# A change to a kernel

A Trainium2 kernel in raw Bass. Each change is traced through the code before it is run; then its result is given, and at the end why.

## The inputs

From the reference program:

~~~python
kernel_name = 'mk_adj_resnorm_d4_adj_r2_8c1f83'
~~~

The reference program's inputs, by name, type and shape:

~~~text
x: float32 [8, 1024, 128]
adj: float32 [8, 1024, 1024]
L0_gnn_Wq: float32 [128, 128]
L0_gnn_bq: float32 [128]
L0_gnn_Wk: float32 [128, 128]
L0_gnn_Wv: float32 [128, 128]
L0_gnn_bv: float32 [128]
L1_gnn_W: float32 [128, 128]
L1_gnn_b: float32 [128]
L2_gnn_W: float32 [128, 128]
L2_gnn_a: float32 [4, 64]
L3_gnn_B: float32 [128, 128]
~~~

## The kernel

This version passes the check below. Parts that the changes do not touch are left out, as marked.

~~~python
from contextlib import ExitStack
import concourse.bass as bass
from concourse import mybir
F32 = mybir.dt.float32
F16 = mybir.dt.float16
BF16 = mybir.dt.bfloat16
ALU = mybir.AluOpType
ACT = mybir.ActivationFunctionType
AX_X = mybir.AxisListType.X
RMAX = bass.bass_isa.ReduceOp.max
P = 128
EPS = 1e-5
# ... lines 13 to 16 left out
STEPS = 4
LOWEST = -3.0e38
TO_EIGHTS = 1.5 * 2.0 ** 26
class Graph:
    def __init__(self, base, turn=None):
        self.base, self.turn = base, turn
        self.parity = base % 2
    def before(self, n=1):
        return Graph(self.base - n, self.turn)
    def count(self, per, k=0):
        n = self.base * per + k
        return n if self.turn is None else self.turn * (2 * per) + n
    def count_own(self, per, k):
        n = (self.base // 2) * per + k
        return n if self.turn is None else self.turn * per + n
def gnn_kernel(nc, x, adj, Wq, bq, Wk, WvT, bv, W1T, b1, W2, a2, B3, out):
    NB, N, D = x.shape
    T = N // P
    H = a2.shape[0]
    DH = D // H
    SCALE = float(D) ** -0.5
    VW = 2 * DH + 2
    HW = DH + 1
    assert D == P and T == 8 and NB % 2 == 0
    x_v = x.rearrange("b (t p) d -> b p t d", p=P)
    adj_v = adj.rearrange("b (t p) m -> b p t m", p=P)
    out_v = out.rearrange("b (t p) d -> b p t d", p=P)
# ... lines 44 to 50 stand in the diff
    soft = [("st", g) for g in range(T)]
    between_scores = s_groups[5:] + at[4:] + [None]
    first_between = s_groups[5:] + at[0:5]
    softmax = [group for pair in zip(soft, between_scores) for group in pair if group]
    first_softmax = [group for pair in zip(soft, first_between) for group in pair]
    gat = [("mask", 0), ("mask", 1)] + [("c", g) for g in range(2 * H)]
# ... lines 57 to 67 stand in the diff
    assert len(ORDER["full"]) % SLOTS == 0
    SHIFT = {"first": -len(ORDER["first"]) % SLOTS, "full": 0, "last": 0}
    OLDER = ("x2T", "wh", "sj", "mask", "c", "out3")
    ctx = ExitStack()
    with ctx:
        def sb(name, shape, dt):
            return ctx.enter_context(nc.sbuf_tensor(name, shape, dt))
        def sem(name):
            return ctx.enter_context(nc.semaphore(name))
# ... lines 77 to 80 left out
        C_OF = [cmat[:, 0, :, :], cmat[:, 1, :, :], maskb[:, :, :], cmat[:, 0, :, :]]
        C_LAST = [cmat[:, 0, :, :], cmat[:, 1, :, :], adjTs[NB % 2][:, :, :], maskb[:, :, :]]
# ... lines 83 to 85 left out
        VALS = {"full": values_in(cmat[:, 1, :, :]), "last": values_in(adjs[NB % 2][:, :, :])}
# ... lines 87 to 92 left out
        x3 = sb("x3", [P, T, D], F32)
# ... lines 94 to 96 left out
        x2T = sb("x2T", [P, N], F32)
        agg1T, agg3T = qT, x2T
        vparts = sb("vparts", [P, T, H, 3, VW], BF16)
# ... lines 100 to 104 left out
        wh = sb("wh", [P, T, D + 2 * H], F32)
        sjrow = sb("sjrow", [P, 2, N], F32)
        steps = sb("steps", [P, STEPS, N], BF16)
# ... lines 108 to 117 left out
        wq_s = sb("wq_s", [P, D], F32)
        wk_s = sb("wk_s", [P, D], F32)
        wqk = sb("wqk", [P, D], F32)
# ... lines 121 to 123 left out
        wext = sb("wext", [P, D + 2 * H], F32)
        bv_s = sb("bv_s", [P, D], F32)
        b1_s = sb("b1_s", [P, D], F32)
        bqcol = sb("bqcol", [P, 2], F32)
# ... lines 128 to 141 left out
        steepsi = sb("steepsi", [P, T, H], F32)
        minussi = sb("minussi", [P, T, H], F32)
# ... lines 144 to 149 left out
        Z = ctx.enter_context(nc.psum_tensor("Z", [P, 2, 512], F32))
        qk_in = sem("qk_in")
# ... lines 152 to 159 left out
        dve_init = sem("dve_init")
        pool_init = sem("pool_init")
        act_init = sem("act_init")
        wqk_full = sem("wqk_full")
        full = {n: sem(f"{n}_full") for n in
                ("xT", "q", "v", "at", "s", "st", "agg1", "out1", "x2T", "wh", "sj", "mask", "c", "agg3", "out3")}
        read = {n: sem(f"{n}_read") for n in full if n != "out3"}
# ... lines 167 to 177 left out
        sj_in = [sem("sj_in0"), sem("sj_in1")]
# ... lines 179 to 192 left out
        minussi_made = sem("minussi_made")
# ... lines 194 to 196 left out
        vals_made = sem("vals_made")
        high_made = sem("high_made")
# ... lines 199 to 204 stand in the diff
        last_num = sem("last_num")
        rgat_made = sem("rgat_made")
# ... lines 207 to 214 left out
            return slot_[:, :, :].rearrange("p b (a c) -> p (b a) c", a=2)
        def whole(slot_):
# ... lines 217 to 222 stand in the diff
            with engine.Fori(0, NB // 2 - 2) as turn:
                step("full", Graph(2, turn))
                step("full", Graph(3, turn))
            step("full", Graph(NB - 2))
            step("full", Graph(NB - 1))
            step("last", Graph(NB))
        @block.sync
        def _(sp):
            def load(dst, src, loaded):
                sp.dma_start(dst, src).then_inc(loaded, 16)
            def on_all_partitions(row, n):
                return row.rearrange("(a d) -> a d", a=1).broadcast_to([P, n])
            load(x0[:, :, :], x_v[0], x_in)
            load(wq_s[:, :], Wq, qk_in)
            load(wk_s[:, :], Wk, qk_in)
            load(bqcol[:, 0:1], bq.rearrange("(p a) -> p a", a=1), qk_in)
            load(wv_s[:, :], WvT, wv_in)
            load(bv_s[:, :], on_all_partitions(bv, D), bv_in)
            load(wext[:, 0:D], W2, heads_in)
            load(csum[:, 0, :, :].rearrange("p t c -> p (t c)")[:, 0:2 * D],
                 a2.rearrange("(a h) c -> a (h c)", a=1).broadcast_to([P, 2 * D]), heads_in)
# ... lines 244 to 246 left out
            def number(g):
                return g.base if g.turn is None else g.turn * 2 + g.base
            def spread_sj(o):
                sp.wait_ge(read["sj"], o.count(1, 1))
# ... lines 251 to 257 stand in the diff
                sp.dma_start(sjrow[:, h % 2, :], sj_dram[h:h + 1, :].broadcast_to([P, N])).then_inc(sj_in[h % 2], 16)
            def store(g):
                for k in range(2):
                    ts = slice(4 * k, 4 * k + 4)
                    sp.wait_ge(normed[3], g.count(2, k + 1))
                    sp.dma_start(out_v[number(g)][:, ts, :], x3[:, ts, :]).then_inc(stored, 16)
            def step(kind, g):
# ... lines 265 to 276 stand in the diff
            program(sp, step)
            store(Graph(NB - 1))
            sp.wait_ge(stored, 32 * NB)
        @block.gpsimd
        def _(pool):
            def load_adj(g):
                n = g.base if g.turn is None else g.turn * 2 + g.base
# ... lines 284 to 294 stand in the diff
            pool.memset(vv[:, :, D:D + 1], 1.0).then_inc(pool_init, 1)
            pool.wait_ge(pool_init, 3)
            pool.wait_ge(bv_in, 16)
            def bias_x0(g):
                pool.wait_ge(full["xT"], g.count(1, 1))
                pool.tensor_tensor(x0[:, :, :], x0[:, :, :], bv_s[:, :].unsqueeze(1).broadcast_to([P, T, D]),
# ... lines 301 to 322 left out
            def norm_apply(layer, g, xn, k):
                ts = slice(4 * k, 4 * k + 4)
                pool.tensor_tensor(xn[:, ts, :], xn[:, ts, :], meanvar[:, layer, ts, 0:1].broadcast_to([P, 4, D]),
                                   ALU.subtract).then_inc(centred, 1)
                pool.wait_ge(centred, g.count(2, k + 1))
                pool.tensor_tensor(xn[:, ts, :], xn[:, ts, :], rstd[:, layer, ts].unsqueeze(2).broadcast_to([P, 4, D]),
                                   ALU.mult).then_inc(normed[layer], 1)
# ... lines 330 to 333 left out
            def values_of(kind, o, n):
                vals, hs = VALS[kind], PIECES[kind][n]
                if n == 0:
                    pool.wait_ge(ex_made, o.count(1, 1))
                    pool.nop(nofuse=True)
                    for m in range(2):
                        pool.tensor_copy(vals[:, :, :, m * HW + DH], ex[:, m, :, :]).then_inc(vals_made, 1)
                heads = wh[:, :, 0:D].rearrange("p t (h d) -> p t h d", h=H)
                for m in range(2):
                    at = m * HW
                    pool.tensor_tensor(vals[:, :, hs, at:at + DH], heads[:, :, hs, :],
                                       ex[:, m, :, hs].unsqueeze(3).broadcast_to([P, T, hs.stop - hs.start, DH]),
                                       ALU.mult).then_inc(vals_made, 1)
# ... lines 347 to 353 stand in the diff
                pieces = len(PIECES[kind])
# ... lines 355 to 365 stand in the diff
                    pool.wait_ge(read["c"], o.count(2 * H, 2 * h + 2))
                    if h == 0:
                        pool.wait_ge(read["mask"], o.count(2, 2))
# ... lines 369 to 372 left out
                    f = [ex[:, 2 + n, :, h].unsqueeze(2).broadcast_to([P, T, HW]) for n in range(2)]
                    pool.tensor_tensor(num[:, :, :], msum[:, :, h * HW:(h + 1) * HW], cs[:, :, HW:VW], ALU.subtract)\
# ... lines 375 to 380 left out
            def add_diagonal(g):
                pool.wait_ge(full["agg1"], g.count(2, 2))
# ... lines 383 to 386 left out
            def step(kind, g):
# ... lines 388 to 395 left out
                if kind != "first":
# ... lines 397 to 399 left out
                    if o.turn is not None or o.base < NB - 2:
                        pool.wait_ge(full["c"], o.count(2 * H, 2 * H))
                        load_adj(Graph(o.base + 2, o.turn))
                if kind != "last":
                    degree_of(g)
                if kind != "first":
                    for k in range(2):
                        pool.wait_ge(split3, o.count(10, 5 * k + 1))
                        norm_apply(2, o, x3, k)
                if kind != "last":
                    for k in range(2):
                        rstd_of(1, g, [k])
            program(pool, step)
# ... lines 413 to 422 stand in the diff
                    act.wait_ge(degrees, g.count(3))
                for t in range(T):
                    if t >= STEPS:
                        act.wait_ge(rowsums, g.count(T, t - STEPS + 1))
                    act.activation(steps[:, t % STEPS, :], adjs[g.parity][:, t, :], ACT.Copy,
                                   accum_out=rowacc[:, t:t + 1]).then_inc(rowsums, 1)
            def take(kind, g, name, k, dst, src):
                act.wait_ge(full[name], g.count(PER[name], k + 1))
                return act.activation(dst, src, ACT.Copy)
            def make_maskb(g, tiles):
                for t in tiles:
                    if t == 0:
                        act.wait_ge(full["st"], g.count(T))
                        if g.turn is not None or g.base > 1:
                            act.wait_ge(full["c"], g.before().count(2 * H, -2))
                    if t % 4 == 0:
                        act.wait_ge(adj_in[g.parity][t // 4], g.count_own(16, 16))
                    act.activation(maskb[:, t, :], adjs[g.parity][:, t, :], ACT.Copy, bias=-NEG, scale=NEG)\
                        .then_inc(maskb_made, 1)
            def take_sums(name, g, dst, halves=range(2)):
                for c in halves:
                    act.wait_ge(full[name], g.count(2, c + 1))
                    act.activation(dst[:, c * 512:(c + 1) * 512], Z[:, c, :], ACT.Copy).then_inc(read[name], 1)
            def take_group(kind, g, name, k):
                o = g.before()
                src = slot(kind, name, k)
# ... lines 449 to 454 stand in the diff
                    take(kind, g, name, k, vv[:, :, 0:D], by_tile(src)).then_inc(read[name], 1)
                elif name == "at":
                    take(kind, g, name, k, adjTs[g.parity][:, k, :], whole(src)).then_inc(read[name], 1)
                elif name == "x2T":
                    take(kind, o, name, k, x2T[:, :], whole(src)).then_inc(read[name], 1)
                elif name == "wh":
                    take(kind, o, name, k, wh[:, 4 * k:4 * k + 4, :], quarters(src)[:, :, 0:D + 2 * H])\
                        .then_inc(read[name], 1)
                elif name == "sj":
                    take(kind, o, name, k, sjT, whole(src)[0:H, :]).then_inc(read[name], 1)
            def factors(o):
                act.wait_ge(exin_made, o.count(5, 5))
                act.activation(ex[:, :, :, :], exin[:, :, :, :], ACT.Exp).then_inc(ex_made, 1)
            def step_tile(kind, o, n):
                h, t = STEP_TILES[kind][n]
# ... lines 470 to 478 stand in the diff
                if g.turn is not None or g.base > 0 or n >= 2:
                    act.wait_ge(probs_used, g.count(T, n - 1))
                act.activation(probs[:, n % 2, :, :], slot(kind, "st", n)[:, :, :], ACT.Exp).then_inc(read["st"], 1)
            def step(kind, g):
                o = g.before()
                for name, k in {"first": first_opening, "full": opening, "last": heads_last}[kind]:
# ... lines 485 to 488 left out
                else:
                    for n in range(T):
                        exp_tile(kind, g, n)
                        if kind == "first":
                            take_group(kind, g, *first_between[n])
                        elif n < T - 1:
# ... lines 495 to 501 left out
                    if kind == "first":
                        for k in range(5, T):
                            take_group(kind, g, "at", k)
                if kind != "first":
                    for n in range(made, len(STEP_TILES[kind])):
# ... lines 507 to 516 stand in the diff
            program(act, step)
        @block.vector
        def _(dve):
            dve.wait_ge(ident_made, 2)
            dve.tensor_copy(ident16[:, :], identf[:, :]).then_inc(dve_init, 1)
            def project_heads():
                dve.wait_ge(heads_in, 32)
                heads = wext[:, 0:D].rearrange("p (h d) -> p h d", h=H)
                for n in range(2):
                    dve.tensor_tensor(rest[:, n * D:(n + 1) * D].rearrange("p (h d) -> p h d", h=H), heads,
                                      abc[:, :, n, :], ALU.mult).then_inc(dve_init, 1)
                for n in range(2):
                    dve.wait_ge(dve_init, 2 + n)
                    dve.tensor_reduce(wext[:, D + n * H:D + (n + 1) * H],
                                      rest[:, n * D:(n + 1) * D].rearrange("p (h d) -> p h d", h=H), AX_X, ALU.add)\
                        .then_inc(dve_init, 1)
                dve.wait_ge(dve_init, 5)
# ... lines 534 to 539 left out
            def guards(kind, g, tiles):
                for n in range(tiles.start, tiles.stop + 2):
                    if n < tiles.stop:
                        row_maximum(kind, g, n)
                    if tiles.start < n <= tiles.stop:
                        t = n - 1
                        dve.wait_ge(read["s"], g.count(T, t + 1))
# ... lines 547 to 553 left out
            def row_maximum(kind, g, t):
# ... lines 555 to 558 left out
                dve.tensor_tensor_reduce(out=s, in0=s, in1=maskb[:, t, :], scale=1.0, scalar=LOWEST,
                                         op0=ALU.add, op1=ALU.max, accum_out=smax[:, t:t + 1]).then_inc(read["s"], 1)
            def guard_heads(o):
                si = wh[:, :, D:D + H]
                sj = wh[:, :, D + H:D + 2 * H]
                m = mall[:, :].unsqueeze(1).broadcast_to([P, T, H])
                dve.wait_ge(read["wh"], o.count(2, 2))
                dve.tensor_reduce(mloc[:, :], si.rearrange("p t h -> p h t"), AX_X, ALU.max).then_inc(mloc_made, 1)
                dve.tensor_scalar(steepsi[:, :, :], si, STEEP, None, ALU.mult)
                dve.tensor_scalar(minussi[:, :, :], si, -1.0, None, ALU.mult).then_inc(minussi_made, 1)
                dve.wait_ge(mall_made, o.count(1, 1))
                dve.tensor_tensor(exin[:, 0, :, :], si, m, ALU.subtract).then_inc(exin_made, 1)
                dve.tensor_tensor(wsj[:, :, :], sj, m, ALU.add).then_inc(exin_made, 1)
# ... lines 572 to 578 left out
            def take_part(kind, o, n, part):
                hs = PIECES[kind][n]
# ... lines 581 to 587 stand in the diff
                c_of = (C_OF if kind == "full" else C_LAST)[h]
                if kind == "full":
                    if h == 1:
                        dve.wait_ge(low_made, o.count(NP, NP))
                    elif h == 2 and (o.turn is not None or o.base < NB - 1):
                        dve.wait_ge(full["st"], o.count(T, 2 * T))
                    elif h == 3:
                        dve.wait_ge(full["c"], o.count(2 * H, 2))
                for t in tiles:
                    if (h, t) in STEP_TILES[kind]:
                        n = STEP_TILES[kind].index((h, t))
                        dve.wait_ge(step_made, o.count(H * T, n + 1))
# ... lines 600 to 609 stand in the diff
                dve.wait_ge(probs_used, g.count(T, 4 * k + 4))
                dve.reciprocal(rden[:, 4 * k:4 * k + 4], zq[:, :, D]).then_inc(rden_made, 1)
                dve.wait_ge(rden_made, g.count(2, k + 1))
                if k == 0:
                    dve.wait_ge(x0_biased, g.count(1, 1))
                for j in range(4):
                    t = 4 * k + j
                    ins = dve.scalar_tensor_tensor(x1[:, t, :], zq[:, j, 0:D], rden[:, t:t + 1], x0[:, t, :],
                                                   ALU.mult, ALU.add)
                ins.then_inc(y_made[0], 1)
            def norm_stats(layer, g, xn, k):
                dve.wait_ge(y_made[layer], g.count(2, k + 1))
                for t in range(4 * k, 4 * k + 4):
                    ins = dve.bn_stats(stats[:, t, :], xn[:, t, :])
                ins.then_inc(stats_made[layer], 1)
                dve.wait_ge(stats_made[layer], g.count(2, k + 1))
                dve.nop(nofuse=True)
                for t in range(4 * k, 4 * k + 4):
                    ins = dve.bn_aggr(meanvar[:, layer, t, :], stats[:, t, :])
                ins.then_inc(meanvar_made[layer], 1)
            def norm_apply(layer, g, xn, k):
                dve.wait_ge(rstd_made[layer], g.count(2, k + 1))
                for t in range(4 * k, 4 * k + 4):
                    ins = dve.tensor_scalar(xn[:, t, :], xn[:, t, :], meanvar[:, layer, t, 0:1], rstd[:, layer, t:t + 1],
                                            ALU.subtract, ALU.mult)
                ins.then_inc(normed[layer], 1)
            def split_half(parts, k, src, done, g, per, at):
# ... lines 637 to 640 left out
                dve.tensor_tensor(left, src, parts[:, 0, ts, :], ALU.subtract).then_inc(done, 1)
# ... lines 642 to 644 left out
                dve.tensor_tensor(parts[:, 2, ts, :], left, parts[:, 1, ts, :], ALU.subtract).then_inc(done, 1)
# ... lines 646 to 660 left out
            def sums_of_masks(kind, o, k):
                dve.wait_ge(full["mask"], o.count(2, k + 1))
                if k == 0 and kind != "last":
                    dve.wait_ge(probs_used, o.count(T, 2 * T))
                dve.tensor_copy(msum[:, 4 * k:4 * k + 4, :], quarters(slot(kind, "mask", k))[:, :, 0:H * HW])\
                    .then_inc(read["mask"], 1)
            def sums_of_head(kind, o, h, k):
# ... lines 668 to 672 left out
                dve.tensor_reduce(csum[:, h % 2, 4 * k:4 * k + 4, :], src, AX_X, ALU.add).then_inc(read["c"], 1)
            def combine_last_head(kind, o, k):
                h, ts = H - 1, slice(4 * k, 4 * k + 4)
                sums = quarters(slot(kind, "c", 2 * h + k))
                if k == 0:
                    dve.wait_ge(read["mask"], o.count(2, 2))
# ... lines 679 to 683 left out
                dve.tensor_tensor(num2[:, ts, :], sums[:, :, 0:HW], f[0], ALU.mult).then_inc(read["c"], 1)
# ... lines 685 to 687 left out
                dve.wait_ge(read["c"], o.count(2 * H, 2 * h + k + 1))
# ... lines 689 to 706 left out
            def layer1_out(kind, g, k):
# ... lines 708 to 710 left out
                if k == 0:
                    dve.wait_ge(degrees, g.count(3, 3))
                    if kind == "first":
# ... lines 714 to 717 left out
                ins.then_inc(read["out1"], 1)
                dve.wait_ge(read["out1"], g.count(2, k + 1))
# ... lines 720 to 722 left out
            def layer3_out(kind, o, k):
                s = by_tile(slot(kind, "out3", k))
                dve.wait_ge(full["out3"], o.count(2, k + 1))
                dve.wait_ge(normed[2], o.count(2, k + 1))
                for j in range(4):
                    t = 4 * k + j
# ... lines 729 to 765 stand in the diff
                sums_of_head(kind, o, 2, 1)
                head_out(o, 1)
                head_out(o, 2)
                for k in range(2):
                    combine_last_head(kind, o, k)
                    head_out(o, 3, slice(4 * k, 4 * k + 4))
                    norm_stats(2, o, x3, k)
                split_x3(o, 0)
                split_x3(o, 1)
            def step(kind, g):
                o = g.before()
                if kind == "last":
# ... lines 778 to 780 left out
                    for k in range(2):
                        layer3_out(kind, o, k)
                        norm_stats(3, o, x3, k)
                    norm_apply(3, o, x3, 0)
                    norm_apply(3, o, x3, 1)
                    return
                dve.wait_ge(read["xT"], g.count(1, 1))
# ... lines 788 to 790 left out
                dve.wait_ge(read["q"], g.count(1, 1))
# ... lines 792 to 818 left out
                if kind == "full":
                    mins(kind, o, 0, range(7, T))
                    mins(kind, o, 1)
                norm_apply(0, g, x1, 0)
                context(g, 1)
                norm_stats(0, g, x1, 1)
                if kind == "full":
                    sums_of_masks(kind, o, 0)
                    mins(kind, o, 2)
                    sums_of_masks(kind, o, 1)
                norm_apply(0, g, x1, 1)
# ... lines 830 to 833 left out
                if kind == "full":
                    sums_of_head(kind, o, 0, 1)
                    mins(kind, o, 3, range(0, 4))
                    sums_of_head(kind, o, 1, 0)
                    mins(kind, o, 3, range(4, T))
                    sums_of_head(kind, o, 1, 1)
                    last_heads(kind, o)
# ... lines 841 to 861 stand in the diff
                    (was, j), of = ORDER[kind][n - SLOTS], g
                elif kind == "first":
                    return slot(kind, name, k)
                elif g.turn is None and g.base == 1:
                    (was, j), of = ORDER["first"][n - SLOTS], g.before()
                else:
                    (was, j), of = ORDER["full"][n - SLOTS], g.before()
                if was in OLDER:
                    of = of.before()
                if was == "out3":
                    pe.wait_ge(y_made[3], of.count(2, j + 1))
                else:
                    pe.wait_ge(read[was], of.count(PER[was], j + 1))
                return slot(kind, name, k)
            def transposes(kind, g, h, name, src):
                s = whole(claim(kind, h, name, 0))
# ... lines 878 to 880 left out
            def project(kind, g, name):
                if name == "xT":
# ... lines 883 to 888 stand in the diff
                        last = pe.matmul(s[:, c, :], wqk[:, :], xT[:, c * 512:(c + 1) * 512], start=True, stop=True)
                    last.then_inc(full["q"], 1)
                else:
                    s = by_tile(claim(kind, g, "v", 0))
                    if kind == "first":
                        pe.wait_ge(wv_in, 16)
                    for t in range(T):
                        last = pe.matmul(s[:, t, :], xT[:, t * P:(t + 1) * P], wv_s[:, :], start=True, stop=True)
                    last.then_inc(full["v"], 1)
# ... lines 898 to 903 stand in the diff
                    last = pe.matmul(s[:, t, :], adjs[g.parity][:, t, m * P:(m + 1) * P], ident16[:, :],
                                     start=True, stop=True)
# ... lines 906 to 915 left out
            def head_inputs(kind, g, name, k):
                o = g.before()
                if name == "x2T":
                    pe.wait_ge(normed[1], o.count(2, 2))
                    transposes(kind, o, g, "x2T", x2)
                elif name == "wh":
                    s = quarters(claim(kind, g, "wh", k))
                    pe.wait_ge(read["x2T"], o.count(1, 1))
                    for j in range(4):
                        t = 4 * k + j
# ... lines 926 to 931 stand in the diff
                        last = pe.matmul(s[0:H, c, :], wext[:, D + H:D + 2 * H], x2T[:, c * 512:(c + 1) * 512],
                                         start=True, stop=True)
                    last.then_inc(full["sj"], 1)
            def scores(kind, g, n):
                c = n // 4
# ... lines 937 to 942 stand in the diff
                        pe.matmul(s[:, j, q * P:(q + 1) * P], maskb[:, 4 * c + q, kt * P:(kt + 1) * P],
                                  ident16[:, :], start=q == 0, stop=False, skip_group_check=True)
# ... lines 945 to 955 stand in the diff
                        pe.wait_ge(read["agg1"], g.count(1))
                elif n == 4:
                    pe.wait_ge(y_made[0], g.count(2, 1))
                pe.wait_ge(read["st"], g.count(T, n + 1))
                for j in range(2):
                    kt = 2 * (n % 4) + j
                    for q in range(4):
                        last = pe.matmul(zq[:, q, 0:D + 1], probs[:, n % 2, j, q * P:(q + 1) * P], vv[:, kt, :],
                                         start=kt == 0 and q % 2 == 0, stop=kt == T - 1, skip_group_check=True)
                last.then_inc(probs_used, 1)
            def mask_sums(kind, g, k):
# ... lines 967 to 973 stand in the diff
                        for part in range(3):
                            last = pe.matmul(s[:, j, 0:H * HW], adjs[o.parity][:, t, jt * P:(jt + 1) * P],
                                             vparts[:, t, :, part, HW:VW], start=t == 0 and part == 0,
                                             stop=t == T - 1 and part == 2)
                last.then_inc(full["mask"], 1)
            def head_sums(kind, g, n):
                o = g.before()
                h = n // 2
                c_of = (C_OF if kind == "full" else C_LAST)[h]
                s = quarters(claim(kind, g, "c", n))
                for j in range(4):
                    jt = 4 * (n % 2) + j
# ... lines 986 to 992 stand in the diff
                            last = pe.matmul(s[:, j, 0:3 * VW], c_tile, vparts[:, t, h, :, :], start=t == 0, stop=t == T - 1)
                        else:
                            for part in range(3):
                                last = pe.matmul(s[:, j, 0:VW], c_tile, vparts[:, t, h, part, :],
                                                 start=t == 0 and part == 0, stop=t == T - 1 and part == 2)
                last.then_inc(full["c"], 1)
            def aggregate(kind, g, of, agg, out, parts, mat, second_half, aggT, weights, inside=None):
                for c in range(2):
                    for t in range(T):
                        if c == 0 and t == 4:
                            pe.wait_ge(*second_half)
                        for part in range(3):
                            last = pe.matmul(Z[:, c, :], parts[:, part, t, :], mat[:, t, c * 512:(c + 1) * 512],
                                             start=t == 0 and part == 0, stop=t == T - 1 and part == 2)
# ... lines 1007 to 1011 left out
            def times_weights(kind, g, of, agg, out, aggT, weights, k):
                s = by_tile(claim(kind, g, out, k))
                pe.wait_ge(read[agg], of.count(2, k + 1))
# ... lines 1015 to 1018 left out
            def layer1(kind, g):
                pe.wait_ge(split1, g.count(8, 4))
                pe.wait_ge(y_made[0], g.count(2, 2))
                pe.wait_ge(read["at"], g.count(T, T))
                aggregate(kind, g, g, "agg1", "out1", parts1, adjTs[g.parity], (split1, g.count(8, 8)), agg1T, w1_s)
            def finish_layer1(kind, g):
                times_weights(kind, g, g, "agg1", "out1", agg1T, w1_s, 1)
            def layer3(kind, g):
# ... lines 1027 to 1032 stand in the diff
            def step(kind, g):
                for name, k in {"first": first_opening, "full": opening, "last": heads_last}[kind]:
                    group(kind, g, name, k)
                if kind != "last":
                    between = between_scores if kind == "full" else first_between
                    for n in range(T):
                        scores(kind, g, n)
# ... lines 1040 to 1047 stand in the diff
                    pe.wait_ge(late_in, 48)
                else:
                    for name, k in ORDER[kind]:
                        if name == "mask":
                            mask_sums(kind, g, k)
                        elif name == "c":
# ... lines 1054 to 1056 left out
                if kind == "first":
                    finish_layer1(kind, g)
                    pe.wait_ge(dve_init, 5)
                else:
                    layer3(kind, g)
            def group(kind, g, name, k):
                if name in ("xT", "q", "v"):
                    project(kind, g, name)
                elif name == "at":
# ... lines 1066 to 1096 left out
~~~

## The check

Each version is built for the chip and then run in the instruction-level simulator with its race detector on. The run must end, and the outputs must be finite and agree with the reference within bounds. A version can fail by a data race, a semaphore race, a deadlock, NaN or inf, wrong values, a read of memory that it has not written, or a refusal by the build. The simulator fills memory that was never written with NaN and refuses most reads of bytes that still belong to an earlier tile.

## Change 1, to the kernel above

~~~diff
--- before.py
+++ after.py
@@ -44,7 +44,7 @@
     sj_dram = nc.dram_tensor("sj_rows", (H, N), F32).ap()
     at, s_groups = [("at", m) for m in range(T)], [("s", t) for t in range(T)]
     heads_up = [("x2T", 0), ("wh", 0), ("wh", 1), ("sj", 0)]
-    heads_last = [("x2T", 0), ("sj", 0), ("wh", 0), ("wh", 1)]
+    heads_last = [("x2T", 0), ("wh", 0), ("wh", 1), ("sj", 0)]
     opening = [("xT", 0), at[0], at[1], ("q", 0), at[2], ("v", 0), s_groups[0], heads_up[0], s_groups[1], at[3],
                s_groups[2], heads_up[1], s_groups[3], heads_up[2], heads_up[3], s_groups[4]]
     first_opening = [("xT", 0), ("q", 0), ("v", 0)] + s_groups[:5]
@@ -57,11 +57,14 @@
     ORDER = {
         "first": first_opening + first_softmax + at[5:] + [("out1", 0), ("out1", 1)],
         "full": opening + softmax + gat + [("out1", 0), ("out1", 1), ("out3", 0), ("out3", 1)],
-        "last": heads_last + gat[2:6] + gat[:2] + gat[6:] + [("out3", 0), ("out3", 1)],
+        "last": heads_last + gat[2:4] + gat[:2] + gat[4:] + [("out3", 0), ("out3", 1)],
     }
     every_tile = [(h, t) for h in range(H) for t in range(T)]
     STEP_TILES = {"full": every_tile, "last": [(h, t) for h, t in every_tile if t % 4 != 3]}
+    ROWS = {"full": [0, 1, 2, 3], "last": [1, 2, 3]}
+    assert H == 4
     NP = 2
+    SPLIT_BY_DVE = {"full": 0, "last": 1}
     PACE = [0, 2, 2, 3, 3, 2, 2, 3]
     PIECES = {"full": [slice(0, H // 2), slice(H // 2, H)], "last": [slice(h, h + 1) for h in range(H)]}
     SLOTS = 3
@@ -199,6 +202,8 @@
         rest_made = sem("rest_made")
         middle_made = sem("middle_made")
         low_made = sem("low_made")
+        first_split = sem("first_split")
+        sjb_full = sem("sjb_full")
         step_made = sem("step_made")
         c_made = sem("c_made")
         num_made = sem("num_made")
@@ -217,6 +222,10 @@
             return slot_[:, :, :].rearrange("p b c -> p (b c)")
         def by_tile(slot_):
             return whole(slot_).rearrange("p (t c) -> p t c", c=P)
+        def rows_in(kind, o, h):
+            return o.count(32, 16 * sum(1 for row in ROWS[kind] if row % 2 == h % 2 and row <= h))
+        def row_of(kind, h):
+            return whole(Z) if kind == "last" and h == 0 else sjrow[:, h % 2, :]
         def program(engine, step):
             step("first", Graph(0))
             step("full", Graph(1))
@@ -251,7 +260,7 @@
                 sp.dma_start(sj_dram, sjT).then_inc(sj_kept, 16)
                 sp.wait_ge(sj_kept, o.count(16, 16))
             def fetch_sj(kind, o, h):
-                if h >= 2:
+                if h >= 2 and h - 2 in ROWS[kind]:
                     sp.wait_ge(step_made, o.count(H * T, sum(1 for tile in STEP_TILES[kind] if tile[0] < h - 1)))
                     if kind == "last":
                         sp.wait_ge(c_made, o.count(H * T, (h - 1) * T))
@@ -265,12 +274,12 @@
                 o = g.before()
                 if kind != "first":
                     spread_sj(o)
-                    fetch_sj(kind, o, 0)
-                    fetch_sj(kind, o, 1)
-                    if g.turn is not None or g.base > 1:
-                        store(o.before())
-                    fetch_sj(kind, o, 2)
-                    fetch_sj(kind, o, 3)
+                    for h in ROWS[kind]:
+                        if kind == "full" and h == 2 and (g.turn is not None or g.base > 1):
+                            store(o.before())
+                        fetch_sj(kind, o, h)
+                if kind == "last":
+                    store(o.before())
                 if kind != "last" and (g.turn is not None or g.base < NB - 1):
                     sp.wait_ge(y_made[0], g.count(2, 2))
                     sp.dma_start(x0[:, :, :], x_v[number(Graph(g.base + 1, g.turn))]).then_inc(x_in, 16)
@@ -284,11 +293,11 @@
                 for k in range(2):
                     ts = slice(4 * k, 4 * k + 4)
                     pool.dma_start(adjs[g.parity][:, ts, :], adj_v[n][:, ts, :]).then_inc(adj_in[g.parity][k], 16)
-            load_adj(Graph(0))
             pool.memset(identf[:, :], 0.0).then_inc(ident_made, 1)
             pool.wait_ge(ident_made, 1)
             pool.affine_select(out=identf[:, :], in_=identf[:, :], compare_op=ALU.not_equal, fill=1.0,
                                base=0, pattern=[[-1, P]], channel_multiplier=1).then_inc(ident_made, 1)
+            load_adj(Graph(0))
             load_adj(Graph(1))
             pool.memset(powers[:, :, 0], -0.5).then_inc(pool_init, 1)
             pool.memset(powers[:, :, 1], -1.0).then_inc(pool_init, 1)
@@ -347,7 +356,7 @@
             def take_off(kind, o, n, minus, into, part_made, made):
                 hs = PIECES[kind][n]
                 v = VALS[kind][:, :, hs, :]
-                pool.wait_ge(part_made, o.count(NP, n + 1))
+                pool.wait_ge(part_made, o.count(NP, n + 1 - SPLIT_BY_DVE[kind]))
                 pool.tensor_tensor(v if into is None else vparts[:, :, hs, into, :], v, vparts[:, :, hs, minus, :],
                                    ALU.subtract).then_inc(made, 1)
             def split_values(kind, o):
@@ -355,11 +364,11 @@
                 for n in range(pieces + 2):
                     if n < pieces:
                         values_of(kind, o, n)
-                    if 1 <= n < pieces + 1:
+                    if 1 + SPLIT_BY_DVE[kind] <= n < pieces + 1:
                         take_off(kind, o, n - 1, 0, None, high_made, rest_made)
                     if n == (1 if kind == "full" else pieces + 1) and (o.turn is not None or o.base > 0):
                         rstd_of(3, o.before())
-                    if n >= 2:
+                    if n >= 2 + SPLIT_BY_DVE[kind]:
                         take_off(kind, o, n - 2, 1, 2, middle_made, low_made)
             def combine_heads(o):
                 for h in range(H - 1):
@@ -413,10 +422,11 @@
             rstd_of(3, Graph(NB - 1))
         @block.scalar
         def _(act):
-            act.wait_ge(wqk_full, 1)
-            act.activation(wqk[:, :], Z[:, 0, 0:D], ACT.Copy)
-            act.activation(bqcol[:, 1:2], Z[:, 1, 0:1], ACT.Copy, scale=SCALE).then_inc(act_init, 1)
-            act.wait_ge(act_init, 1)
+            def take_query_weights():
+                act.wait_ge(wqk_full, 1)
+                act.activation(wqk[:, :], Z[:, 0, 0:D], ACT.Copy)
+                act.activation(bqcol[:, 1:2], Z[:, 1, 0:1], ACT.Copy, scale=SCALE).then_inc(act_init, 1)
+                act.wait_ge(act_init, 1)
             def sum_rows(g):
                 if g.turn is not None or g.base > 0:
                     act.wait_ge(c_made, g.count(H * T))
@@ -449,6 +459,8 @@
                 if name == "xT":
                     take(kind, g, name, k, xT[:, :], whole(src)).then_inc(read[name], 1)
                 elif name == "q":
+                    if kind == "first":
+                        take_query_weights()
                     act.wait_ge(full["q"], g.count(1, 1))
                     act.activation(qT[:, :], whole(src), ACT.Identity, bias=bqcol[:, 1:2], scale=SCALE).then_inc(read["q"], 1)
                 elif name == "v":
@@ -470,9 +482,11 @@
                 if n >= STEPS:
                     was_h, was_t = STEP_TILES[kind][n - STEPS]
                     act.wait_ge(c_made, o.count(H * T, was_h * T + was_t + 1))
-                if t == 0:
-                    act.wait_ge(sj_in[h % 2], o.count(32, 16 * (h // 2) + 16))
-                act.activation(steps[:, n % STEPS, :], sjrow[:, h % 2, :], ACT.Relu, bias=steepsi[:, t, h:h + 1],
+                if t == 0 and h in ROWS[kind]:
+                    act.wait_ge(sj_in[h % 2], rows_in(kind, o, h))
+                elif t == 0:
+                    act.wait_ge(sjb_full, 1)
+                act.activation(steps[:, n % STEPS, :], row_of(kind, h), ACT.Relu, bias=steepsi[:, t, h:h + 1],
                                scale=STEEP).then_inc(step_made, 1)
             def exp_tile(kind, g, n):
                 act.wait_ge(full["st"], g.count(T, n + 1))
@@ -507,10 +521,14 @@
                         step_tile(kind, o, n)
                 if kind != "last":
                     sum_rows(g)
-                    take_sums("agg1", g, agg1T)
-                more = kind != "last" and (g.turn is not None or g.base < NB - 1)
+                    if kind == "first":
+                        for c in range(2):
+                            make_maskb(Graph(1), range(4 * c, 4 * c + 4))
+                            take_sums("agg1", g, agg1T, [c])
+                    else:
+                        take_sums("agg1", g, agg1T)
                 for c in range(2):
-                    if more:
+                    if kind == "full" and (g.turn is not None or g.base < NB - 1):
                         make_maskb(Graph(g.base + 1, g.turn), range(4 * c, 4 * c + 4))
                     if kind != "first":
                         take_sums("agg3", o, agg3T, [c])
@@ -581,7 +599,7 @@
                 if part == 0:
                     dve.wait_ge(vals_made, o.count(2 + 2 * NP, 2 * n + 4))
                 else:
-                    dve.wait_ge(rest_made, o.count(NP, n + 1))
+                    dve.wait_ge(rest_made, o.count(NP, n + 1 - SPLIT_BY_DVE[kind]))
                 dve.tensor_copy(vparts[:, :, hs, part, :], VALS[kind][:, :, hs, :])\
                     .then_inc((high_made, middle_made)[part], 1)
             def mins(kind, o, h, tiles=range(T)):
@@ -600,10 +618,12 @@
                         dve.tensor_tensor(c_of[:, t, :], steps[:, n % STEPS, :], adjs[o.parity][:, t, :], ALU.min)\
                             .then_inc(c_made, 1)
                     else:
-                        dve.wait_ge(sj_in[h % 2], o.count(32, 16 * (h // 2) + 16))
-                        if h == 0:
+                        if h in ROWS[kind]:
+                            dve.wait_ge(sj_in[h % 2], rows_in(kind, o, h))
+                        else:
+                            dve.wait_ge(sjb_full, 1)
                             dve.wait_ge(minussi_made, o.count(1, 1))
-                        dve.scalar_tensor_tensor(c_of[:, t, :], sjrow[:, h % 2, :], minussi[:, t, h:h + 1],
+                        dve.scalar_tensor_tensor(c_of[:, t, :], row_of(kind, h), minussi[:, t, h:h + 1],
                                                  adjs[o.parity][:, t, :], ALU.is_ge, ALU.mult).then_inc(c_made, 1)
             def context(g, k):
                 zq = quarters(Z)
@@ -729,37 +749,45 @@
                     ins = dve.scalar_tensor_tensor(x3[:, t, :], s[:, j, :], dcol[o.parity][:, t:t + 1], x3[:, t, :],
                                                    ALU.mult, ALU.add)
                 ins.then_inc(y_made[3], 1)
-            def finish_layer3(g):
-                norm_stats(3, g, x3, 0)
-                norm_stats(3, g, x3, 1)
-                norm_apply(3, g, x3, 0)
-                norm_apply(3, g, x3, 1)
+            def split_first_piece(o):
+                v = VALS["last"][:, :, 0, :]
+                part = [vparts[:, :, 0, n, :] for n in range(3)]
+                dve.wait_ge(vals_made, o.count(2 + 2 * NP, 4))
+                dve.tensor_copy(part[0], v).then_inc(first_split, 1)
+                dve.wait_ge(first_split, 1)
+                dve.tensor_tensor(v, v, part[0], ALU.subtract).then_inc(first_split, 1)
+                dve.wait_ge(first_split, 2)
+                dve.tensor_copy(part[1], v).then_inc(first_split, 1)
+                dve.wait_ge(first_split, 3)
+                dve.tensor_tensor(part[2], v, part[1], ALU.subtract).then_inc(first_split, 1)
             def layer2_of_last(o):
                 kind = "last"
-                mins(kind, o, 0, range(0, 2))
-                take_part(kind, o, 0, 0)
-                mins(kind, o, 0, range(2, 4))
+                mins(kind, o, 0, range(0, 3))
+                split_first_piece(o)
+                mins(kind, o, 0, range(3, 6))
                 take_part(kind, o, 1, 0)
-                take_part(kind, o, 0, 1)
-                mins(kind, o, 0, range(4, T))
+                mins(kind, o, 0, range(6, T))
                 take_part(kind, o, 2, 0)
                 take_part(kind, o, 1, 1)
-                mins(kind, o, 1, range(0, 4))
+                mins(kind, o, 1, range(0, 2))
                 take_part(kind, o, 3, 0)
                 take_part(kind, o, 2, 1)
-                mins(kind, o, 1, range(4, T))
+                mins(kind, o, 1, range(2, 5))
                 take_part(kind, o, 3, 1)
-                finish_layer3(o.before())
+                mins(kind, o, 1, range(5, T))
                 sums_of_head(kind, o, 0, 0)
                 sums_of_head(kind, o, 0, 1)
-                mins(kind, o, 2, range(0, 4))
+                norm_stats(3, o.before(), x3, 0)
+                norm_stats(3, o.before(), x3, 1)
+                mins(kind, o, 2)
+                sums_of_masks(kind, o, 0)
+                norm_apply(3, o.before(), x3, 0)
+                norm_apply(3, o.before(), x3, 1)
+                mins(kind, o, 3, range(0, 4))
+                sums_of_masks(kind, o, 1)
                 sums_of_head(kind, o, 1, 0)
-                mins(kind, o, 2, range(4, T))
+                mins(kind, o, 3, range(4, T))
                 sums_of_head(kind, o, 1, 1)
-                mins(kind, o, 3, range(0, 4))
-                sums_of_masks(kind, o, 0)
-                mins(kind, o, 3, range(4, T))
-                sums_of_masks(kind, o, 1)
             def last_heads(kind, o):
                 head_out(o, 0)
                 sums_of_head(kind, o, 2, 0)
@@ -841,21 +869,24 @@
                 for k in range(2):
                     layer1_out(kind, g, k)
                     norm_stats(1, g, x2, k)
-                if kind == "full":
+                final = g.turn is None and g.base == NB - 1
+                if kind == "full" and not final:
                     layer3_out(kind, o, 0)
                     layer3_out(kind, o, 1)
                 norm_apply(1, g, x2, 0)
                 norm_apply(1, g, x2, 1)
+                if final:
+                    layer3_out(kind, o, 0)
+                    layer3_out(kind, o, 1)
             program(dve, step)
         @block.tensor
         def _(pe):
             pe.wait_ge(ident_made, 2)
-            pe.wait_ge(qk_in, 48)
-            pe.matmul(Z[:, 0, 0:D], wq_s[:, :], wk_s[:, :], start=True, stop=True)
-            pe.matmul(Z[:, 1, 0:1], wk_s[:, :], bqcol[:, 0:1], start=True, stop=True).then_inc(wqk_full, 1)
-            pe.wait_ge(act_init, 1)
-            pe.wait_ge(dve_init, 1)
-            pe.wait_ge(pool_init, 3)
+            def query_weights():
+                pe.wait_ge(qk_in, 48)
+                pe.matmul(Z[:, 0, 0:D], wq_s[:, :], wk_s[:, :], start=True, stop=True)
+                pe.matmul(Z[:, 1, 0:1], wk_s[:, :], bqcol[:, 0:1], start=True, stop=True).then_inc(wqk_full, 1)
+                pe.wait_ge(act_init, 1)
             def claim(kind, g, name, k):
                 n = ORDER[kind].index((name, k))
                 if n >= SLOTS:
@@ -883,6 +914,8 @@
                     pe.wait_ge(x_in, g.count(16, 16))
                     transposes(kind, g, g, "xT", x0)
                 elif name == "q":
+                    if kind == "first":
+                        query_weights()
                     s = claim(kind, g, "q", 0)
                     pe.wait_ge(read["xT"], g.count(1, 1))
                     for c in range(2):
@@ -898,6 +931,8 @@
             def transpose_adj(kind, g, m):
                 s = by_tile(claim(kind, g, "at", m))
                 if m == 0:
+                    if kind == "first":
+                        pe.wait_ge(dve_init, 1)
                     for half in adj_in[g.parity]:
                         pe.wait_ge(half, g.count_own(16, 16))
                 for t in range(T):
@@ -926,6 +961,12 @@
                         last = pe.matmul(s[:, j, 0:D + 2 * H], x2T[:, t * P:(t + 1) * P], wext[:, :], start=True, stop=True)
                     last.then_inc(full["wh"], 1)
                 else:
+                    if kind == "last":
+                        pe.wait_ge(read["agg3"], o.count(2))
+                        for c in range(2):
+                            last = pe.matmul(Z[:, c, :], wext[:, D + H:D + H + 1].broadcast_to([P, P]),
+                                             x2T[:, c * 512:(c + 1) * 512], start=True, stop=True)
+                        last.then_inc(sjb_full, 1)
                     s = claim(kind, g, "sj", 0)
                     pe.wait_ge(read["x2T"], o.count(1, 1))
                     for c in range(2):
@@ -937,6 +978,8 @@
                 s = claim(kind, g, "st", n)
                 for j in range(2):
                     kt = 2 * (n % 4) + j
+                    if kind == "first" and n == 0 and j == 0:
+                        pe.wait_ge(dve_init, 1)
                     if n % 4 == 0 and j == 0:
                         pe.wait_ge(guarded, g.count(T, 4 * c + 4))
                     for q in range(4):
@@ -945,11 +988,13 @@
                     last = pe.matmul(s[:, j, :], xT[:, kt * P:(kt + 1) * P], qT[:, c * 512:(c + 1) * 512],
                                      start=False, stop=True, skip_group_check=True)
                 last.then_inc(full["st"], 1)
-            def context(g, n):
+            def context(kind, g, n):
                 c = n // 4
                 zq = quarters(Z)
                 if n == 0:
                     pe.wait_ge(read["v"], g.count(1, 1))
+                    if kind == "first":
+                        pe.wait_ge(pool_init, 3)
                     if g.turn is not None or g.base > 1:
                         pe.wait_ge(read["agg3"], g.before(2).count(2, 2))
                     if g.turn is not None or g.base > 0:
@@ -967,7 +1012,7 @@
                 o = g.before()
                 s = quarters(claim(kind, g, "mask", k))
                 if k == 0:
-                    pe.wait_ge(low_made, o.count(NP, len(PIECES[kind])))
+                    pe.wait_ge(low_made, o.count(NP, len(PIECES[kind]) - SPLIT_BY_DVE[kind]))
                 for j in range(4):
                     jt = 4 * k + j
                     for t in range(T):
@@ -986,7 +1031,10 @@
                     for t in range(T):
                         if n % 2 == 0 and j == 0:
                             if kind == "last" and t == 0:
-                                pe.wait_ge(low_made, o.count(NP, h + 1))
+                                if h == 0:
+                                    pe.wait_ge(first_split, 4)
+                                else:
+                                    pe.wait_ge(low_made, o.count(NP, h))
                             pe.wait_ge(c_made, o.count(H * T, h * T + t + 1))
                         c_tile = c_of[:, t, jt * P:(jt + 1) * P]
                         if h < H - 1:
@@ -1027,6 +1075,8 @@
                 o = g.before()
                 pe.wait_ge(split3, o.count(10, 5))
                 pe.wait_ge(diag_added, o.count(1, 1))
+                if kind == "last":
+                    pe.wait_ge(c_made, o.count(H * T, T))
                 aggregate(kind, g, o, "agg3", "out3", parts3, adjTs[o.parity], (split3, o.count(10, 10)), agg3T, b3_s,
                           None if kind == "last" else lambda: finish_layer1(kind, g))
                 times_weights(kind, g, o, "agg3", "out3", agg3T, b3_s, 1)
@@ -1040,8 +1090,8 @@
                         if between[n]:
                             group(kind, g, *between[n])
                         if n >= 1:
-                            context(g, n - 1)
-                    context(g, T - 1)
+                            context(kind, g, n - 1)
+                    context(kind, g, T - 1)
                 if kind == "first":
                     for m in range(5, T):
                         transpose_adj(kind, g, m)
~~~

### Trace

**Step 1. Hunks in order.**
- `heads_last`: now x2T, wh0, wh1, sj.
- `ORDER["last"]`: c0, c1, mask0, mask1, c2 to c7, out3. New `ROWS`, `SPLIT_BY_DVE`.
- New semaphores `first_split`, `sjb_full`; helpers `rows_in`, `row_of` (PSUM `Z` for head 0 of "last").
- SP: row fetches follow `ROWS`; the "last" store comes after them.
- Pool: `load_adj(Graph(0))` after the identity; `take_off` counts shifted by one in "last".
- ACT: query weights taken inside "q"; step tiles use `row_of`; `make_maskb(Graph(1))` interleaved with agg1.
- DVE: `mins` waits, `split_first_piece`, reordered `layer2_of_last`, late `layer3_out` in the final full step.
- PE: startup waits moved; broadcast matmul into `Z`; `first_split` waits; `c_made` wait before layer 3.

**Step 2. Startup: does any reader lose its wait?**
PE transposes x0 behind `ident_made` 2 and `x_in`. Then "q" calls `query_weights`, which waits `qk_in` 48 and increments `wqk_full`; ACT takes xT, then waits `wqk_full`, copies both Z pieces and increments `act_init`. PE waits `act_init` 1, so there is no cycle, and `wqk` is ready before the q matmul. In "first" order the first shown use of `ident16` is `scores` n=0, after `dve_init` 1; "at" comes later. The column of ones in `vv` is first used in `context`, behind `pool_init` 3. The body of the "s" groups is left out.

**Step 3. maskb for Graph 1 before agg1 is taken.**
`act.wait_ge(full["st"], g.count(T))` with g=Graph(1) is 8: every score group of graph 0 has read maskb. `adj_in[1]` needs 16, issued by Pool at startup. Neither depends on agg1 being read. The full branch keeps the condition base < NB-1.

**Step 4. Row DMA counts.**
For "last", o.base=NB-1, and each `sj_in` received 32 per earlier graph. h=1 waits 32(NB-1)+16, h=2 the same on parity 0, h=3 the full +32 on parity 1. Fetches 1 and 2 overwrite rows 3 and 2 of the previous graph. ACT read those before it took the new sj, and `read["sj"]` precedes the fetch. Fetch 3 waits step tiles of heads 0 and 1 (12) and `c_made` +16, so row 1 is finished, including the tiles DVE reads. For "full", `rows_in` gives 16,16,32,32 as before. Is parity 0 left short in "last"? Only row 2 is fetched, and nothing shown waits for more.

**Step 5. The Z broadcast.**
PE waits `read["agg3"]` at 2(NB-1), which covers graph NB-2; agg1 of NB-1 was already awaited by `finish_layer1`. x2T is ready, since wh0 on the same queue waited `read["x2T"]`. The operand `wext[:, D+H:D+H+1].broadcast_to([P, P])` is a [128,128] stationary tile with free step 0; its product puts sj of head 0 on every partition. Each matmul writes 512 fp32, one bank, with `start=True`. Partition dim 0 still steps one row, and dim 1 is an element step of zero. Both readers wait `sjb_full` 1, incremented once. Layer 3 overwrites Z only after `c_made` reaches +8, so ACT's tiles (each consumed by a min) and DVE's two reads are done.

**Step 6. Two engines reading Z.**
ACT reads both banks for t=0,1,2,4,5,6; DVE reads both for t=3 and 7. Tile t=7 follows DVE's min for t=6, whose `step_made` wait covers ACT's last Z read. Tile t=3 is different: ACT's n=3 has no `c_made` wait, and n=4, n=5 wait only tiles 0 and 1. Nothing orders these against DVE's t=3. The Trainium skill's PSUM page says that a ScalarE read and a VectorE read of one bank and quadrant collide on the chip. It is no data race by value, since neither writes. In practice `split_first_piece` stands between DVE's t=2 and t=3 and waits Pool's values, which gives ACT time for t=4 to 6; that is timing, not a semaphore. Whether the check flags a pair of reads is not stated by the printed lines. This stays open as a risk.

**Step 7. Operand legality of DVE's Z read.**
`scalar_tensor_tensor` takes one PSUM tensor, a [P,1] SBUF pointer scalar and an SBUF tensor, so only one tensor input is PSUM. `minussi_made` is awaited before the t=3 read; in "full" the branch is never reached, because `every_tile` covers it.

**Step 8. Split counts.**
Pieces 1..3 pass through high, rest, middle and low; each semaphore climbs 1,2,3. Pool n=2: rest of piece 1 waits high 1. n=3: rest 2 waits high 2, low 1 waits middle 1. n=4: rest 3 waits high 3, low 2 waits middle 2. n=5: rstd, then low 3 waits middle 3. DVE's part-1 calls wait rest n=1,2,3. `take_part(3,0)` wants `vals_made` +10, made at Pool n=3, which needs only high 1 earlier. Piece 0: `vals_made` +4 is two count copies plus two products; the four ops chain on `first_split` 1 to 4. PE c0 waits 4; heads 1, 2 and 3 wait low 1, 2, 3; masks come after c0 and wait low 3.

**Step 9. Deadlock in the new "last" order.**
Pool's rstd at n=5 waits `norm_stats(3)`, which DVE issues after sums of c0, c1. Those need `first_split` and head 0's mins, not low 3. Rstd then frees low 3 and mask0. Slots: c0←wh0, c1←wh1, mask0←sj, mask1←c0, c2←c1, c3←mask0, c4←mask1, c5←c2. DVE order c0, c1, mask0, mask1, c2, c3 meets each claim. Mins of head 2 and of head 3's first half need only ACT steps and rows. Row 3 needs `c_made` +16, reached before `sums_of_head(0,0)`.

**Step 10. Late layer3_out and store.**
`norm_apply(1)` waits Pool's rstd, which in the shown step order does not wait for `layer3_out`. PE's wh0 claim waits `y_made[3]` of NB-2, produced before DVE leaves the step; x2T claims the out1 slot. `norm_stats(3)` waits the same `y_made[3]`. The store of NB-2 waits `normed[3]`, which DVE issues before `last_heads`, so a `stored` wait in the unseen `head_out` could be met. Earlier msum and csum readers precede new writes: DVE's finished NB-2 heads depend on Pool's sums.

**Step 11. Weighing.**
Counts, slots and waits agree on every traced trip. The riskiest new access is the unordered ACT and DVE read of Z in step 6; the value side is closed by `sjb_full` and the `c_made` wait before layer 3, while the bank side is closed only by timing. The expectation is a pass, with a bank conflict as the main alternative.

Verdict before the run: it passes the check (chance of passing: 66 in 100).

### Result

The version failed with a data race.

~~~text
PsumBankConflict: PSUM bank conflict (core 0): DVE READ(Z) and the earlier Activation READ(Z) both use PSUM bank 6, partitions 0-31, and nothing orders them: the earlier instruction is Activation instruction #574 and engine DVE is only synchronized with Activation instructions through #571.
Prior Instruction I-2117 : ACT Activation wait:S[c_made]>=226 out=[dt.bfloat16@steps_set+1024:[[4096, 128], [1, 1024]]] in=[dt.float32@Z_set:[[1024, 128], [1, 1024]], dt.float32@steepsi_set+24:[[32, 128], [1, 1]], 100000000000000000000, 0] func=ActivationFunctionType.Relu  update:S[step_made]++1
Current Instruction I-4832 : DVE TensorScalarPtr wait:S[minussi_made]>=8 out=[dt.float16@cmat_set+3072:[[16384, 128], [1, 1024]]] in=[dt.float32@Z_set:[[1024, 128], [1, 1024]], dt.float32@minussi_set+12:[[32, 128], [1, 1]], dt.float16@adj1_set+3072:[[8192, 128], [1, 1024]]] op0=AluOpType.is_ge reverse0=False op1=AluOpType.mult reverse1=False apply_transpose=False is_tensor_scalar_addr=False is_scalar_tensor_tensor=True is_tensor_tensor_scan=False negate_second_output=False  update:S[c_made]++1
~~~

## Trying a fix

Step 6 found this fault: #574 is the step tile n=5, whose `c_made` wait of 226 is 7*32+2, and the DVE instruction with output offset 3072 is tile t=3. DVE must wait `step_made` for all six head-0 step tiles before reading `Z`.

~~~diff
--- before.py
+++ after.py
@@ -623,4 +623,5 @@
                         else:
                             dve.wait_ge(sjb_full, 1)
+                            dve.wait_ge(step_made, o.count(H * T, sum(1 for tile in STEP_TILES[kind] if tile[0] <= h)))
                             dve.wait_ge(minussi_made, o.count(1, 1))
                         dve.scalar_tensor_tensor(c_of[:, t, :], row_of(kind, h), minussi[:, t, h:h + 1],
~~~

DVE now waits `step_made` 230, six tiles past 224, so every ACT read of `Z` for head 0 has ended before t=3 and t=7. No cycle should arise: n=4 and n=5 need only `c_made` 225 and 226, which DVE supplied at t=0 and t=1. Layer 3 still waits for all eight mins. The remaining risk is a second fault in the long reordering, such as the later `layer3_out`, the store or a slot claim in left-out lines. Chance of passing: 83 in 100.

The patched version passed the check.

The run confirms that the added `step_made` wait removes the conflict with nothing behind it; the patched version was not run on a chip. It cures the fault and keeps the broadcast into `Z`. It gives up the overlap of DVE's t=3 min with ACT's tiles t=4 to 6; at t=7 the wait adds nothing. "DVE must wait" is too strong: any order between those reads would do. No other place in the printed lines shows the slip.

## Why change 1 failed

The rule comes from the message and agrees with the Trainium skill's PSUM page: two engines on one bank and quadrant must be ordered, reads included. Before the change both engines read `sjrow` in SBUF, behind `sj_in`, where this rule does not apply. Results on the chip can be wrong if the reads overlap: that page reports an error and wrong data for ACT and DVE reads; whether they would overlap here was not measured on a chip.

The trace in hindsight. Step 6 found the exact pair: "Nothing orders these against DVE's t=3." It then set it aside with "Whether the check flags a pair of reads is not stated by the printed lines" and leaned on `split_first_piece` giving ACT time. Step 11 repeated that the bank side was "closed only by timing" and still forecast a pass. A delay is not an order. The printed check names data races without naming bank conflicts, but the PSUM page that step 6 cites counts reads against reads, so the unordered pair was reason to forecast a failure. Calling it "no data race by value" was the wrong test for PSUM.

The recounted figures hold: the 32(NB-1) row counts and the 12 and +16 in step 4, the split counts in step 8, the slot claims in step 9. Step 5's statement that layer 3 cannot overwrite `Z` early is right, but it orders only the writer, not the two readers. The patched version passed with all of these unchanged.

To carry over. When an operand moves from SBUF to PSUM, check every pair of accesses by two different engines to one bank and quadrant, reads against reads included, for an order through semaphores, direct or through a chain of waits; neither the absence of a write nor the time that intervening work takes provides one.
